# A change to a kernel

A Trainium2 kernel in raw Bass. Each change is traced through the code before it is run; then its result is given, and at the end why.

## The inputs

The reference program's inputs, by name, type and shape:

~~~text
x: float32 [625, 1024]
src: int32 [10000]
dst: int32 [10000]
L0_gnn_W: float32 [1024, 1024]
L0_gnn_b: float32 [1024]
L0_ffn_lin0_w: float32 [1024, 1024]
L0_ffn_lin0_b: float32 [1024]
L0_ffn_swi1_w1: float32 [1024, 1024]
L0_ffn_swi1_b1: float32 [1024]
L0_ffn_swi1_w2: float32 [1024, 1024]
L0_ffn_swi1_b2: float32 [1024]
L0_ffn_gate_w: float32 [8, 1024]
L0_ffn_exp_w1: float32 [8, 1024, 1024]
L0_ffn_exp_w3: float32 [8, 1024, 1024]
L0_ffn_exp_w2: float32 [8, 1024, 1024]
L0_ffn_sh_w1: float32 [1024, 2048]
L0_ffn_sh_w3: float32 [1024, 2048]
L0_ffn_sh_w2: float32 [2048, 1024]
L0_ffn_lin1_w: float32 [1024, 1024]
L0_ffn_lin1_b: float32 [1024]
L0_ffn_swi2_w1: float32 [1024, 1024]
L0_ffn_swi2_b1: float32 [1024]
L0_ffn_swi2_w2: float32 [1024, 1024]
L0_ffn_swi2_b2: float32 [1024]
~~~

## The kernel

This version passes the check below. Parts that the changes do not touch are left out, as marked.

~~~python
import concourse.bass as bass
from concourse import mybir
from contextlib import ExitStack
T = 625
D = 1024
EDGES = 10000
EXPERTS = 8
TOP = 4
P = 128
KC = D // P
TT = 125
NT = T // TT
HT = 314
TP = 2 * HT
EC = EDGES // TT
GROUPS = (40, 40)
BASE = 5120
BIAS = 2048
# ... lines 19 to 21 left out
RING = 4
# ... lines 23 to 26 left out
UNITS_EXPERT = 3 * KC
U_GNN = 0
U_LIN0 = U_GNN + KC
U_SWI1 = U_LIN0 + KC
U_SHA = U_SWI1 + UNITS_UP
U_EXP = U_SHA + UNITS_EXPERT
# ... lines 33 to 36 left out
B_LIN0, B_S1A, B_S1B, B_LIN1, B_S2A, B_S2B = range(6)
def build(nc, x, src, dst, gnn_b, biases, gate, stream, out):
# ... lines 39 to 52 left out
    with ctx:
        def sb(name, shape, dt):
            return ctx.enter_context(nc.sbuf_tensor(name, shape, dt))
        def sem(name):
            return ctx.enter_context(nc.semaphore(name))
# ... lines 58 to 61 left out
        gath = sb("gath", [P, 3 * D + 68], f32)
        yrow = sb("yrow", [P, 3, D], f32)
        raw = sb("raw", [P, RING, D], f32)
        w_hi = sb("w_hi", [P, RING, D], f32r)
        w_lo = sb("w_lo", [P, RING, D], f32r)
        silu = sb("silu", [P, TP], f32)
        prod = sb("prod", [P, 2, TP], f32)
        ident = sb("ident", [P, P], f32)
# ... lines 70 to 73 left out
        dis = sb("dis", [P, NT], f32)
        gnn_bias = sb("gnn_bias", [P, KC], f32)
        ones = sb("ones", [P, 2], f32)
# ... lines 77 to 104 left out
        acc = ctx.enter_context(nc.psum_tensor("acc", [P, 8, 512], f32))
        TPB = 4
        def hl(t, n, w):
            return [t[:, s, 0:n * w].rearrange("p (k w) -> p k w", w=w) for s in range(2)]
        a_hi, a_lo = hl(act_a, KC, TP)
        b_hi, b_lo = hl(act_b, KC, TP)
# ... lines 111 to 113 left out
        c_hi, c_lo = hl(act_x, NT, TP)
        counts = gath[:, 0:NT * TP].rearrange("p (i w) -> p i w", w=TP)
# ... lines 116 to 126 left out
        oh_src = scratch16[:, OHR * 626:OHR * 626 + OHR * HT].rearrange("p (s w) -> p s w", w=HT)
        onehot = yr.bitcast(f16)[:, 0:2 * NT * CAP].rearrange("p (e i c) -> p e i c", e=2, i=NT)
        iota = yr.bitcast(f16)[:, 3776:3776 + TP]
# ... lines 130 to 134 left out
        pw = prod[:, :, :].rearrange("p s w -> p (s w)")
        dst_f = pw[:, 0:EC]
        src_f = pw[:, EC:2 * EC]
        src_m = pw[:, 2 * EC:3 * EC]
# ... lines 139 to 145 stand in the diff
        def halves(t):
            return t.rearrange("p (h n) -> p h n", h=2)
        def back_slot(k):
            return grow[0:TT, k, :] if k < 3 else yrow[0:TT, 0, :]
        def sum_slot(i):
            return yrow[0:TT, 1 + i % 2, :]
# ... lines 152 to 157 stand in the diff
        stage_last = [pw[:, 960 + 128 * n:960 + 128 * n + TP - LAST] for n in range(2)]
        AGG = [(0, 0), (1, 0), (0, 1), (1, 1)] + [(r, q) for r in range(2, NT) for q in range(2)]
        def ysum(m):
            return rows[:, :, :].rearrange("p i d -> p (i d)")[:, m * TP:(m + 1) * TP]
        raw_loaded = [sem(f"raw_loaded{s}") for s in range(RING)]
        hi_split = sem("hi_split")
        lo_split = sem("lo_split")
        unit_done = sem("unit_done")
        const_ready = sem("const_ready")
        ident_zero = sem("ident_zero")
        tri_set = sem("tri_set")
# ... lines 169 to 176 stand in the diff
        counts_hi = sem("counts_hi")
        counts_lo = sem("counts_lo")
        deg_done = sem("deg_done")
        deg_root = sem("deg_root")
        dis_ready = sem("dis_ready")
# ... lines 182 to 203 left out
        ln_lo = sem("ln_lo")
# ... lines 205 to 210 left out
        class Stage:
            def __init__(self, name, base):
                self.base = base
                self.silu = sem(name + "_silu")
# ... lines 215 to 217 left out
        lin0 = Stage("lin0", U_LIN0)
# ... lines 219 to 222 left out
        lin1 = Stage("lin1", U_LIN1)
# ... lines 224 to 305 left out
        def _(sp):
            sp.dma_start(idx_i[0:TT, 0:EC], dst).then_inc(idx_loaded, 16)
            sp.dma_start(idx_i[0:TT, EC:2 * EC], src).then_inc(idx_loaded, 16)
            for i in range(0, NT, 2):
                load_x(sp, i)
            for s in range(RING):
                sp.dma_start(raw[:, s, :], stream[s, :, :]).then_inc(raw_loaded[s], 16)
# ... lines 313 to 316 left out
            def load_four(done, first):
                for s in range(RING):
                    sp.wait_ge(hi_split, done + (s + 1 - RING))
                    sp.wait_ge(lo_split, done + (s + 1 - RING))
# ... lines 321 to 332 left out
        def arrived(eng, u, off):
            s = off % RING
            if isinstance(u, int):
                eng.wait_ge(raw_loaded[s], 16 * ((u + off) // RING + 1))
                if u + off >= RING:
                    eng.wait_ge(unit_done, u + off - RING + 1)
            else:
                eng.wait_ge(raw_loaded[s], u * (16 // RING) + 16 * (off // RING + 1))
                eng.wait_ge(unit_done, u + (off - RING + 1))
            return s
        def split_hi(u, off):
            s = arrived(nc.scalar, u, off)
            nc.scalar.activation(w_hi[:, s, :], raw[:, s, :], ACT.Copy).then_inc(hi_split, 1)
        def split_lo(u, off):
            s = arrived(nc.gpsimd, u, off)
            if isinstance(u, int):
# ... lines 349 to 356 stand in the diff
                      allow_small_or_imprecise_dtypes=True).then_inc(const_ready, 1)
            pool.iota(tok_id[:, :], [[TT, NT]], base=0, channel_multiplier=1,
                      allow_small_or_imprecise_dtypes=True).then_inc(const_ready, 1)
            pool.memset(below[:, :], -float(BASE * BIAS)).then_inc(const_ready, 1)
            pool.memset(ones16[:, :], 1.0).then_inc(const_ready, 1)
            pool.memset(ones[:, :], 1.0).then_inc(const_ready, 1)
            pool.memset(ident[:, :], 0.0).then_inc(ident_zero, 1)
            pool.wait_ge(ident_zero, 1)
            pool.affine_select(out=ident[:, :], in_=ident[:, :], compare_op=ALU.not_equal, fill=1.0, base=0,
                               pattern=[[-1, P]], channel_multiplier=1).then_inc(const_ready, 1)
# ... lines 367 to 372 stand in the diff
                split_lo(U_GNN, m + 3)
            pool.wait_ge(onehot_used, EC)
            pool.wait_ge(gnn_tp, 2 * KC)
# ... lines 376 to 379 left out
            pool.affine_select(out=tri[0:TT, :], in_=tri[0:TT, :], compare_op=ALU.is_gt, fill=0.0, base=0,
                               pattern=[[1, TT]], channel_multiplier=-1).then_inc(tri_set, 1)
            pool.affine_select(out=lower[:, :, :], in_=lower[:, :, :], compare_op=ALU.is_gt, fill=0.0,
                               base=0, pattern=[[1, EXPERTS], [-1, EXPERTS]],
                               channel_multiplier=0).then_inc(tri_set, 1)
            for u in range(U_LIN0, U_SHA):
# ... lines 386 to 463 left out
                                                ).then_inc(back[k], 16)
            for u in range(U_LIN1, UNITS):
                if u + 3 < UNITS:
# ... lines 467 to 472 stand in the diff
            act.activation(rstd[0:TT, 0:1], ones[0:TT, 0:1], ACT.Sqrt)
            def squares(i):
                act.wait_ge(act_chain, i + 1)
                return act.activation(h_hi[0:TT, i, :], rows[0:TT, i, :], ACT.Square, bias=sums[0:TT, 0, i:i + 1],
                                      accum_out=sums[0:TT, 1, i:i + 1])
            for i in range(NT):
                act.wait_ge(x_loaded[i], 32)
                act.activation(h_lo[0:TT, i, :], rows[0:TT, i, :], ACT.Copy, scale=-1.0 / D,
# ... lines 481 to 486 left out
            act.activation(rstd[0:TT, :], mv[0:TT, :, 1], ACT.Sqrt).then_inc(root_ready, 1)
# ... lines 488 to 491 left out
            def xt_high(i):
                for q in range(2):
                    n = 2 * i + q
                    act.wait_ge(xt_done, n + 1)
                    act.activation(a_hi[:, 4 * q:4 * q + 4, i * TT:(i + 1) * TT],
                                   acc[:, XB[n], 0:4 * TT].rearrange("p (k t) -> p k t", k=4),
                                   ACT.Copy).then_inc(xt_hi, 1)
# ... lines 499 to 507 left out
            def h_high(m):
                act.wait_ge(gnn_tp, 2 * m + 1)
                o = slice(m * P, (m + 1) * P)
                act.activation(h_hi[0:TT, 0:4, o], acc[0:TT, 5, :].rearrange("p (i d) -> p i d", d=P),
                               ACT.Copy).then_inc(gnn_hi, 1)
            def h_high_last(m):
# ... lines 514 to 544 stand in the diff
            def root(i):
                act.wait_ge(ln_var, i + 1)
                act.activation(rstd[0:TT, i:i + 1], mv[0:TT, i, 1:2], ACT.Sqrt).then_inc(ln_root, 1)
            def ln_high(i):
                for q in range(2):
                    act.wait_ge(ln_tp, 2 * i + q + 1)
                    act.activation(a_hi[:, 4 * q:4 * q + 4, i * TT:(i + 1) * TT],
                                   acc[:, TPB + (2 * i + q) % 4, 0:500].rearrange("p (k t) -> p k t", k=4),
                                   ACT.Copy).then_inc(ln_hi, 1)
# ... lines 554 to 569 left out
            ln_high(4)
            save_x1(4)
            act.wait_ge(small_loaded, 16)
            def linear_hi(st, o_hi, b, pairs):
# ... lines 574 to 580 stand in the diff
                    split_hi(st.base, 2 * m + 3)
                act.wait_ge(unit_done, st.base + 2 * m + 1)
                if m >= 1:
                    act.wait_ge(st.prod, m)
                kw = {} if b is None else {"bias": bias[:, b, m:m + 1]}
                act.activation(halves(silu[:, :]), acc_dense(0), ACT.Silu, **kw).then_inc(st.silu, 1)
                if st.base + 2 * m + 4 < UNITS:
                    split_hi(st.base, 2 * m + 4)
# ... lines 589 to 595 stand in the diff
                gated_pair(swi1, m, a_hi, B_S1A)
            act.wait_ge(h_copied, KC)
            act.dma_start(h_rows_dram.rearrange("(i p) d -> p i d", p=TT), rows[0:TT, :, :]).then_inc(h_saved, 16)
            for m in range(KC):
                gated_pair(sha, m, b_hi, None)
# ... lines 601 to 603 left out
            def expert_in_hi(e, m):
                act.wait_ge(xe_tp, e * KC + (m + 1))
                act.activation(e_hi[:, m, :], acc[:, TPB + 2 + m % 2, 0:CAP], ACT.Copy).then_inc(xe_hi, 1)
            for m in range(KC):
                split_hi(U_SHA + UNITS_UP, m + 3)
                act.wait_ge(unit_done, U_SHA + UNITS_UP + m + 1)
                if m == 0:
                    act.wait_ge(h_saved, 16)
                act.activation(halves(ysum(m)), acc_dense(m % 2), ACT.Copy).then_inc(sha_y, 1)
                expert_in_hi(0, m)
            def expert(e, nxt):
                base = e * UNITS_EXPERT + U_EXP
                for m in range(KC):
                    split_hi(base, 2 * m + 3)
                    act.wait_ge(unit_done, base + (2 * m + 1))
                    if m >= 1:
                        act.wait_ge(exp.prod, e * KC + m)
                    act.activation(silu[:, 0:CAP], acc[:, 2 * m % 4, 0:CAP], ACT.Silu).then_inc(exp.silu, 1)
                    split_hi(base, 2 * m + 4)
                    act.wait_ge(exp.prod, e * KC + (m + 1))
                    act.activation(g_hi[:, m, :], prod[:, m % 2, 0:CAP], ACT.Copy).then_inc(exp.hi, 1)
                for m in range(KC):
                    split_hi(base, UNITS_UP + m + 3)
                    act.wait_ge(unit_done, base + (UNITS_UP + m + 1))
                    if m >= 2:
                        act.wait_ge(y_tp, e * KC + (m - 1))
                    act.activation(prod[:, m % 2, 0:CAP], acc[:, m % 4, 0:CAP], ACT.Copy).then_inc(yt_copied, 1)
# ... lines 631 to 635 left out
            with act.If(fullest(act) > CAP):
                act.wait_ge(y_tp, EXPERTS * KC)
                with act.Fori(0, OV_ROUNDS) as c:
                    with act.Fori(0, EXPERTS) as e:
                        n = c * EXPERTS + e
                        own = act.value_load(order_i[0:1, bass.ds(e, 1)], min_val=0, max_val=EXPERTS - 1)
                        def load_unit(j, count):
# ... lines 643 to 645 left out
                            act.activation(w_hi[:, OVS, :], ov_raw, ACT.Copy).then_inc(ov_hi, 1)
                            act.wait_ge(ov_unit, count + 1)
                        act.wait_ge(ov_xt, n + 1)
                        for q in range(2):
                            act.activation(e_hi[:, 4 * q:4 * q + 4, 0:OV_SLOTS],
                                           acc[:, TPB + 1 + q, :].rearrange("p (k t) -> p k t", k=4),
                                           ACT.Copy).then_inc(ov_xhi, 1)
                        with act.Fori(0, KC) as m:
                            load_unit(m * 2, n * UNITS_EXPERT + m * 2)
                            load_unit(m * 2 + 1, n * UNITS_EXPERT + m * 2 + 1)
                            act.activation(silu[:, 0:OV_SLOTS], acc[:, 0, 0:OV_SLOTS], ACT.Silu).then_inc(ov_silu, 1)
                            act.wait_ge(ov_prod, n * KC + m + 1)
                            act.activation(g_hi[:, bass.ds(m, 1), 0:OV_SLOTS].rearrange("p m t -> p (m t)"),
                                           prod[:, 0, 0:OV_SLOTS], ACT.Copy).then_inc(ov_ghi, 1)
                        with act.Fori(0, KC) as m:
                            load_unit(m + UNITS_UP, n * UNITS_EXPERT + m + UNITS_UP)
                            act.activation(prod[:, 1, 0:OV_SLOTS], acc[:, 0, 0:OV_SLOTS], ACT.Copy).then_inc(ov_yt, 1)
                act.wait_ge(ov_added, 2 * NT)
            for m in range(KC):
                gated_pair(shb, m, b_hi, None)
            for m in range(KC):
                split_hi(U_SHB + UNITS_UP, m + 3)
# ... lines 668 to 674 stand in the diff
                for r0, r1 in ((0, spread), (spread, TT)):
                    act.dma_start(out_rows[r0:r1, i0:i1, c0:c1], rows[r0:r1, i0:i1, c0:c1]).then_inc(out_saved, 16)
            for m in range(KC):
# ... lines 678 to 687 left out
            store(0, 2, 7 * P, D)
# ... lines 689 to 693 left out
        def _(dve):
            def link(ins):
                chain[1] += 1
                ins.then_inc(chain[0], 1)
                dve.wait_ge(chain[0], chain[1])
            dve.wait_ge(idx_loaded, 32)
# ... lines 700 to 705 left out
            dve.wait_ge(const_ready, 7 + EXPERTS)
            def onehots(j, s):
                dve.tensor_scalar(oh_dst[0:TT, s, :], iota[0:TT, 0:T + 1], dst_f[0:TT, j], None, ALU.is_equal)
                dve.tensor_scalar(oh_src[0:TT, s, :], iota[0:TT, 0:HT], src_m[0:TT, j], src_v[0:TT, j],
                                  ALU.is_equal, ALU.mult).then_inc(onehot_ready, 1)
            def iteration(it, part=range(OHR)):
                for s in part:
                    if isinstance(it, int):
                        if it >= 1:
                            dve.wait_ge(onehot_used, it * OHR + s + 1 - OHR)
                        onehots(slice(it * OHR + s, it * OHR + s + 1), s)
# ... lines 717 to 719 left out
            def decode(g, i):
                if i == 0:
                    dve.wait_ge(onehot_used, sum(GROUPS[:g + 1]))
# ... lines 723 to 745 stand in the diff
                    dve.wait_ge(xt_hi, n + 1)
                    o = slice(4 * q, 4 * q + 4), slice(i * TT, (i + 1) * TT)
                    dve.tensor_tensor(a_lo[:, o[0], o[1]],
                                      acc[:, XB[n], 0:4 * TT].rearrange("p (k t) -> p k t", k=4),
                                      a_hi[:, o[0], o[1]].bitcast(f32), ALU.subtract).then_inc(xt_lo, 1)
            def h_low(m):
                dve.wait_ge(gnn_hi, 2 * m + 1)
                o = slice(m * P, (m + 1) * P)
                dve.tensor_tensor(h_lo[0:TT, 0:4, o], acc[0:TT, 5, :].rearrange("p (i d) -> p i d", d=P),
                                  h_hi[0:TT, 0:4, o].bitcast(f32), ALU.subtract).then_inc(gnn_lo, 1)
            def h_low_last(m):
                dve.wait_ge(gnn_hi, 2 * m + 2)
                o = slice(m * P, (m + 1) * P)
                dve.tensor_tensor(h_lo[0:TT, 4, o], acc[0:TT, H_LAST_BANK[m], 0:P], h_hi[0:TT, 4, o].bitcast(f32),
                                  ALU.subtract).then_inc(gnn_lo, 1)
            dve.memset(a_hi[:, :, T:TP].bitcast(f32), 0.0).then_inc(pads_zero, 1)
            dve.memset(a_lo[:, :, T:TP].bitcast(f32), 0.0).then_inc(pads_zero, 1)
# ... lines 763 to 766 left out
            dve.tensor_scalar(mv[0:TT, :, 1], sums[0:TT, 1, :], 1.0 / D, 1e-5, ALU.mult,
                              ALU.add).then_inc(var_ready, 1)
# ... lines 769 to 771 left out
            dve.tensor_tensor(sums[0:TT, 2, :], sums[0:TT, 0, :], rstd[0:TT, :],
                              ALU.mult).then_inc(shift_ready, 1)
# ... lines 774 to 777 left out
            xt_low(1)
            iteration(8)
            xt_low(2)
# ... lines 781 to 796 stand in the diff
            decode(1, 2)
            decode(1, 3)
            h_low(2)
# ... lines 800 to 805 stand in the diff
            def counts_low(i):
                dve.wait_ge(counts_hi, i + 1)
# ... lines 808 to 823 stand in the diff
            def gathered_rows(n):
                r, q = AGG[n]
                dve.wait_ge(agg_done, n + 1)
                o = rows[0:TT, r, q * 512:(q + 1) * 512]
                dve.scalar_tensor_tensor(out=o, in0=acc[0:TT, n % 4, :], scalar=dis[0:TT, r:r + 1],
                                         in1=o, op0=ALU.mult, op1=ALU.add).then_inc(gnn_x1, 1)
                dve.wait_ge(gnn_x1, n + 1)
                return dve.bn_stats(stats[0:TT, r, q, :], o)
            def ln_normal(i):
                link(dve.bn_aggr(mv[0:TT, i, :], stats[0:TT, i, :, :].rearrange("p h s -> p (h s)")))
                dve.tensor_scalar(mv[0:TT, i, 1:2], mv[0:TT, i, 1:2], 1e-5, None, ALU.add).then_inc(ln_var, 1)
# ... lines 835 to 838 left out
                dve.tensor_scalar(grow[0:TT, i % 3, :], rows[0:TT, i, :], mv[0:TT, i, 0:1], rstd[0:TT, i:i + 1],
                                  ALU.subtract, ALU.mult).then_inc(ln_rows, 1)
            def ln_low(i):
                for q in range(2):
                    dve.wait_ge(ln_hi, 2 * i + q + 1)
                    o = slice(4 * q, 4 * q + 4), slice(i * TT, (i + 1) * TT)
                    dve.tensor_tensor(a_lo[:, o[0], o[1]],
                                      acc[:, TPB + (2 * i + q) % 4, 0:4 * TT].rearrange("p (k t) -> p k t", k=4),
                                      a_hi[:, o[0], o[1]].bitcast(f32), ALU.subtract).then_inc(ln_lo, 1)
# ... lines 848 to 868 left out
            ln_normal(4)
            ln_low(3)
            ln_low(4)
# ... lines 872 to 878 stand in the diff
                dve.wait_ge(unit_done, st.base + 2 * m + 2)
                dve.wait_ge(st.silu, m + 1)
                if tp is not None and m >= 2:
                    dve.wait_ge(tp, m - 1)
                if b is None:
                    dve.tensor_tensor(halves(prod[:, m % 2, :]), acc_dense(1), halves(silu[:, :]),
                                      ALU.mult).then_inc(st.prod, 1)
                else:
                    dve.scalar_tensor_tensor(out=halves(prod[:, m % 2, :]), in0=acc_dense(1),
                                             scalar=bias[:, b, m:m + 1], in1=halves(silu[:, :]),
                                             op0=ALU.add, op1=ALU.mult).then_inc(st.prod, 1)
                if o_lo is not None:
# ... lines 891 to 897 stand in the diff
                dve.wait_ge(h_tp, m + 1)
                if m == 0:
                    dve.wait_ge(x1_saved, 16 * NT)
# ... lines 901 to 903 left out
            for m in range(KC):
                gated_pair(swi1, m, a_hi, a_lo, B_S1B, h_tp)
# ... lines 906 to 910 left out
            def route_scores():
# ... lines 912 to 914 left out
                dve.tensor_tensor(lg[0:TT, :, :], lo, col1[0:TT, :].unsqueeze(2).to_broadcast([TT, NT, EXPERTS]),
                                  ALU.subtract).then_inc(shifted, 1)
# ... lines 917 to 943 left out
            def route_places():
# ... lines 945 to 948 left out
                own = count[0:TT, :].unsqueeze(2).to_broadcast(sq)
# ... lines 950 to 1007 left out
            for m in range(KC):
                gated_pair(sha, m, b_hi, b_lo, None)
                if m == 0:
                    dve.wait_ge(logits_summed, 1)
                    dve.tensor_copy(halves(logits_t), acc[0:EXPERTS, TPB:TPB + 2, 0:HT]).then_inc(logits_copied, 1)
# ... lines 1013 to 1034 left out
            def expert(e, nxt, prev=True):
                base = e * UNITS_EXPERT + U_EXP
                for m in range(KC):
                    dve.wait_ge(unit_done, base + (2 * m + 2))
                    dve.wait_ge(exp.silu, e * KC + (m + 1))
                    dve.tensor_tensor(prod[:, m % 2, 0:CAP], acc[:, (2 * m + 1) % 4, 0:CAP], silu[:, 0:CAP],
                                      ALU.mult).then_inc(exp.prod, 1)
                    dve.wait_ge(exp.hi, e * KC + (m + 1))
                    dve.tensor_tensor(g_lo[:, m, :], prod[:, m % 2, 0:CAP], g_hi[:, m, :].bitcast(f32),
                                      ALU.subtract).then_inc(exp.lo, 1)
# ... lines 1045 to 1056 left out
            def add_back(i):
                for k in range(TOP):
                    dve.wait_ge(back[k], 16 * (i + 1))
                    w = top_w[0:TT, k, i:i + 1]
                    if k == 0:
                        if i >= 2:
                            dve.wait_ge(sum_tp, 2 * (i - 1))
                        dve.tensor_scalar(sum_slot(i), back_slot(k), w, None, ALU.mult).then_inc(back_used, 1)
                    else:
                        dve.wait_ge(back_used, TOP * i + k)
                        dve.scalar_tensor_tensor(out=sum_slot(i), in0=back_slot(k), scalar=w,
                                                 in1=sum_slot(i), op0=ALU.mult,
                                                 op1=ALU.add).then_inc(back_used, 1)
# ... lines 1070 to 1074 left out
            def add_to_sum(bank, i, q, done):
                y = ys[:, 4 * q:4 * q + 4, i * TT:(i + 1) * TT]
                return dve.tensor_tensor(y, y, acc[:, bank, 0:4 * TT].rearrange("p (k t) -> p k t", t=TT),
                                         ALU.add).then_inc(done, 1)
            with dve.If(fullest(dve) > CAP):
# ... lines 1080 to 1085 left out
                with dve.Fori(0, OV_ROUNDS) as c:
                    with dve.Fori(0, EXPERTS) as e:
                        n = c * EXPERTS + e
                        def low_part(count):
                            dve.wait_ge(ov_hi, count + 1)
                            dve.tensor_tensor(w_lo[:, OVS, :], ov_raw, w_hi[:, OVS, :].bitcast(f32),
                                              ALU.subtract).then_inc(ov_lo, 1)
# ... lines 1093 to 1099 left out
                        for q in range(2):
                            dve.wait_ge(ov_xhi, n * 2 + (q + 1))
                            dve.tensor_tensor(e_lo[:, 4 * q:4 * q + 4, 0:OV_SLOTS],
                                              acc[:, TPB + 1 + q, :].rearrange("p (k t) -> p k t", k=4),
                                              e_hi[:, 4 * q:4 * q + 4, 0:OV_SLOTS].bitcast(f32),
                                              ALU.subtract).then_inc(ov_xlo, 1)
                        with dve.Fori(0, KC) as m:
# ... lines 1107 to 1110 left out
                            dve.tensor_tensor(prod[:, 0, 0:OV_SLOTS], acc[:, 1, 0:OV_SLOTS], silu[:, 0:OV_SLOTS],
                                              ALU.mult).then_inc(ov_prod, 1)
# ... lines 1113 to 1115 left out
                            dve.tensor_tensor(at[0], prod[:, 0, 0:OV_SLOTS], at[1].bitcast(f32),
                                              ALU.subtract).then_inc(ov_glo, 1)
# ... lines 1118 to 1129 left out
                for n in range(NT * TOP):
# ... lines 1131 to 1133 left out
                    if k == 0:
                        dve.tensor_scalar(ov_out[0:TT, :], ov_in[0:TT, :], w, None, ALU.mult).then_inc(ov_used, 1)
                    else:
                        dve.wait_ge(ov_used, n)
                        dve.scalar_tensor_tensor(out=ov_out[0:TT, :], in0=ov_in[0:TT, :], scalar=w,
                                                 in1=ov_out[0:TT, :], op0=ALU.mult, op1=ALU.add).then_inc(ov_used, 1)
# ... lines 1140 to 1145 left out
            for m in range(KC):
                gated_pair(shb, m, b_hi, b_lo, None)
# ... lines 1148 to 1151 left out
            for m in range(KC):
                dve.wait_ge(unit_done, U_SHB + UNITS_UP + m + 1)
                if m == 0:
                    dve.wait_ge(sum_used, 2 * NT)
                dve.tensor_tensor(halves(prod[:, m % 2, :]), acc_dense(m % 2), halves(ysum(m)),
                                  ALU.add).then_inc(shb_sum, 1)
# ... lines 1158 to 1164 stand in the diff
                    dve.wait_ge(x1_back, 16)
                r = rows[0:TT, 0:4, m * P:(m + 1) * P]
                dve.tensor_tensor(r, acc[0:TT, TPB + 2 * (m % 2), :].rearrange("p (i d) -> p i d", d=P), r, ALU.add)
                r = rows[0:TT, 4, m * P:(m + 1) * P]
                dve.tensor_tensor(r, tp_tokens(m % 2, 4), r, ALU.add).then_inc(o_rows, 1)
# ... lines 1170 to 1174 left out
            def last_product(h):
                n = slice(h * HT, (h + 1) * HT)
                dve.scalar_tensor_tensor(out=prod[:, 1, n], in0=acc[:, 2 + h, 0:HT], scalar=bias[:, B_S2B, KC - 1:KC],
                                         in1=silu[:, n], op0=ALU.add, op1=ALU.mult).then_inc(swi2.prod, 1)
            def last_rows(h, i0, i1):
                dve.wait_ge(o_tp, KC + h)
                r = rows[0:TT, i0:i1, D - P:D]
                dve.tensor_tensor(r, acc[0:TT, 6 + h, 0:(i1 - i0) * P].rearrange("p (i d) -> p i d", d=P), r,
                                  ALU.add).then_inc(o_rows, 1)
            dve.wait_ge(swi2.silu, KC)
# ... lines 1185 to 1188 left out
            dve.wait_ge(unit_done, UNITS)
# ... lines 1190 to 1192 left out
        def _(pe):
            pe.wait_ge(const_ready, 7 + EXPERTS)
            outs = [acc[0:TT, i, 0:HT] for i in range(NT)]
            def open_counts(g):
                if g >= 1:
                    pe.wait_ge(banks_read, NT * g)
# ... lines 1199 to 1208 left out
            def xt_turn(i):
                pe.wait_ge(xn_ready, i + 1)
                for q in range(2):
# ... lines 1212 to 1214 left out
                    for k in range(4):
                        last = pe.transpose(acc[:, XB[n], k * TT:(k + 1) * TT],
                                            rows[0:TT, i, (4 * q + k) * P:(4 * q + k + 1) * P],
                                            ident[0:TT, 0:TT])
                    last.then_inc(xt_done, 1)
            def products(outs, hi, lo, x_hi, x_lo, first, last):
                for w, xs_ in ((hi, x_hi), (hi, x_lo), (lo, x_hi)):
                    for h, o in enumerate(outs):
                        ins = pe.matmul(o, w, xs_[h], start=(first and w is hi and xs_ is x_hi),
                                        stop=(last and w is lo))
                return ins
            def unit(u, off, x_hi, x_lo, banks, width, ready=None):
                s = off % RING
                if isinstance(u, int):
                    pe.wait_ge(hi_split, u + off + 1)
                    pe.wait_ge(lo_split, u + off + 1)
# ... lines 1231 to 1243 stand in the diff
                pe.wait_ge(hi_split, u + off + 1)
                pe.wait_ge(lo_split, u + off + 1)
                for k in range(KC):
                    if between is not None:
                        between(k)
                    xx = [[t[:, k, h * HT:(h + 1) * HT]] for t in (x_hi, x_lo)]
                    last = products([acc[:, bank, 0:HT]], w_hi[:, s, k * P:(k + 1) * P],
                                    w_lo[:, s, k * P:(k + 1) * P], xx[0], xx[1], k == 0, k == KC - 1)
                return last
            def dense(u, off, x_hi, x_lo, ready=None):
                unit(u, off, x_hi, x_lo, (2 * (off % 2), 2 * (off % 2) + 1), HT, ready)
            def both(hi, lo):
                def ready(k):
                    pe.wait_ge(hi, k + 1)
                    pe.wait_ge(lo, k + 1)
                return ready
            def to_rows(src_t, pair, done):
                for i in range(NT):
                    b = TPB + 2 * pair + (i == 4)
                    last = pe.transpose(acc[0:TT, b, (i % 4) * P:(i % 4) * P + P],
                                        src_t[:, i * TT:(i + 1) * TT], ident[:, :])
                last.then_inc(done, 1)
            def h_turn_first(m):
# ... lines 1267 to 1269 left out
                for i in range(4):
                    last = pe.transpose(acc[0:TT, 5, i * P:(i + 1) * P], stage[:, i * TT:(i + 1) * TT], ident[:, :])
                last.then_inc(gnn_tp, 1)
            def h_turn_last(m):
                pe.wait_ge(gnn_copy, 2 * m + 2 if m < KC - 2 else 2 * KC)
                if H_LAST_BANK[m] == 5:
# ... lines 1276 to 1285 stand in the diff
                pe.wait_ge(gnn_copy, 2 * m - 1)
                half_unit(U_GNN, m, a_hi, a_lo, GNN_BANKS[0], 0, turn_last).then_inc(gnn_half, 1)
                pe.wait_ge(gnn_copy, 2 * m)
                half_unit(U_GNN, m, a_hi, a_lo, GNN_BANKS[1], 1, turn_first).then_inc(unit_done, 1)
# ... lines 1290 to 1297 left out
            batch(8)
            pe.wait_ge(pads_zero, 2)
            pe.wait_ge(xt_lo, 2 * 3)
# ... lines 1301 to 1306 stand in the diff
            gnn_unit(1)
            open_counts(1)
            for it in range(10, 15):
                batch(it)
            gnn_unit(2)
            for it in range(15, 20):
# ... lines 1313 to 1324 stand in the diff
            def aggregate(n):
                r, q = AGG[n]
                if n >= 4:
                    pe.wait_ge(gnn_x1, n - 3)
                if n == 0:
                    pe.wait_ge(gnn_lo, 2 * 4)
                    pe.wait_ge(banks_read, NT * len(GROUPS))
                if n == 2:
                    pe.wait_ge(gnn_lo, 2 * KC)
                o = slice(q * 512, (q + 1) * 512)
                for i in range(NT):
                    if n == 0:
                        pe.wait_ge(counts_lo, i + 1)
                    c = slice(r * TT, (r + 1) * TT)
                    last = products([acc[0:TT, n % 4, :]], c_hi[0:TT, i, c], c_lo[0:TT, i, c],
                                    [h_hi[0:TT, i, o]], [h_lo[0:TT, i, o]], i == 0, i == NT - 1)
                last.then_inc(agg_done, 1)
            def ln_turn(i):
                pe.wait_ge(ln_rows, i + 1)
                for q in range(2):
                    n = 2 * i + q
                    if n >= 4:
                        pe.wait_ge(ln_lo, n - 3)
# ... lines 1348 to 1367 left out
            def linear(st, x_hi, x_lo, first_ready, freed):
                for m in range(KC):
# ... lines 1370 to 1373 left out
                    dense(st.base, m, x_hi, x_lo, first_ready if m == 0 else None)
            def gated(st, x_hi, x_lo, first_ready, after=None, freed=None):
                for m in range(KC):
                    if m >= 1:
                        pe.wait_ge(st.silu, m)
                    elif freed is not None:
                        freed()
                    dense(st.base, 2 * m, x_hi, x_lo, first_ready if m == 0 else None)
                    if m >= 1:
                        pe.wait_ge(st.prod, m)
                    dense(st.base, 2 * m + 1, x_hi, x_lo)
                    if after is not None:
                        after(m)
            pe.wait_ge(ln_lo, 2 * 3)
            pe.wait_ge(gnn_x1, len(AGG) - 1)
# ... lines 1389 to 1402 stand in the diff
                    pe.wait_ge(h_copied, m - 1)
                to_rows(prod[:, m % 2, :], m % 2, h_tp)
            gated(swi1, b_hi, b_lo, both(lin0.hi, lin0.lo), lambda m: h_turn(m - 1) if m >= 1 else None,
                  lambda: pe.wait_ge(lin0.lo, KC - 1))
            h_turn(KC - 1)
            def sha_extra(m):
                if m == 0:
                    pe.wait_ge(gate_split, 2)
                    pe.wait_ge(h_copied, KC)
                    outs = [acc[:, TPB + h, 0:HT] for h in range(2)]
                    for k in range(KC):
                        xx = [[t[:, k, h * HT:(h + 1) * HT] for h in range(2)] for t in (a_hi, a_lo)]
                        last = products(outs, gate_hi[:, k * P:(k + 1) * P], gate_lo[:, k * P:(k + 1) * P],
                                        xx[0], xx[1], k == 0, k == KC - 1)
# ... lines 1417 to 1457 left out
            for m in range(KC):
                if m >= 2:
                    pe.wait_ge(sha_y, m - 1)
                elif m == 0:
                    pe.wait_ge(sha.silu, KC)
# ... lines 1463 to 1476 left out
            def expert(e, nxt):
                base = e * UNITS_EXPERT + U_EXP
# ... lines 1479 to 1484 left out
                for j in range(UNITS_UP):
                    m = j // 2
                    if m >= 2:
                        pe.wait_ge(exp.silu if j % 2 == 0 else exp.prod, e * KC + (m - 1))
                    unit(base, j, e_hi, e_lo, (j % 4,), WIDTHS[e], in_ready if j == 0 else None)
                for m in range(KC):
                    if m >= 4:
                        pe.wait_ge(yt_copied, e * KC + (m - 3))
                    elif m == 0:
                        pe.wait_ge(exp.silu, e * KC + KC)
# ... lines 1495 to 1605 left out
def kernel(**inputs):
# ... lines 1607 to 1612 left out
    def pairs(a, b):
# ... lines 1614 to 1616 left out
    halves = []
# ... lines 1618 to 1644 left out
~~~

## The check

Each version is built for the chip and then run in the instruction-level simulator with its race detector on. The run must end, and the outputs must be finite and agree with the reference within bounds. A version can fail by a data race, a semaphore race, a deadlock, NaN or inf, wrong values, a read of memory that it has not written, or a refusal by the build. The simulator fills memory that was never written with NaN and refuses most reads of bytes that still belong to an earlier tile. The race detector takes semaphore waits and drains, with what follows from them, as order. Queue order serves between TensorE's matmuls and transposes, except in the row-tile case below; on another engine it does not order a compute instruction's write after an earlier compute instruction's read, whatever the distance. It also counts as data races, when nothing orders them, two engines on one PSUM bank and 32-partition quadrant, reads included; two matmuls from different row tiles of one tiling mode into one bank and quadrant; and two Pool instructions in which different Q7 cores both read or both write the same 16 partitions, the cores being counted from each operand's start partition. A wait on an engine's compute instruction covers its earlier compute instructions. Most reads of SBUF or PSUM bytes last written under another tensor's name are refused, padding included.

## Change 1, to the kernel above

~~~diff
--- before.py
+++ after.py
@@ -139,7 +139,8 @@
         src_v = pw[:, 3 * EC:4 * EC]
         idx_i = pw[:, 4 * EC:6 * EC].bitcast(i32)
         upper_i = [silu[:, 0:HT].bitcast(i32), pw[:, 6 * EC:6 * EC + HT].bitcast(i32)]
-        lower_c = silu[:, HT:2 * HT]
+        self_hot = gath[:, 0:NT * HT // 2].bitcast(bf16).rearrange("p (i w) -> p i w", w=HT)
+        ident16 = gath[:, 800:800 + P // 2].bitcast(bf16)
         below = pw[:, 800:800 + HT // 2].bitcast(bf16)
         def acc_dense(s):
             return acc[:, 2 * s:2 * s + 2, 0:HT]
@@ -152,6 +153,8 @@
         XB = (5, 6, 7, 5, 6, 7, 5, 7, 5, 7)
         XB_LAST = (None, None, None, 0, 1, 2, 3, 5, 6, 7)
         GNN_BANKS = (6, 7)
+        LIN0_PAIRS = (0, 1, 3, 2, 0, 1, 3, 2)
+        LIN1_PAIRS = (0, 1) * 4
         H_LAST_BANK = (5, 5, 5, 5, 5, 5, 7, 6)
         LAST = (NT - 1) * TT
         stage = yr[:, 2208:2208 + LAST]
@@ -169,8 +172,11 @@
         idx_loaded = sem("idx_loaded")
         x_loaded = [sem(f"x_loaded{i}") for i in range(NT)]
         small_loaded = sem("small_loaded")
+        self_ready = sem("self_ready")
         onehot_ready = sem("onehot_ready")
         onehot_used = sem("onehot_used")
+        upper_ready = sem("upper_ready")
+        high_copied = sem("high_copied")
         counts_read = sem("counts_read")
         banks_read = sem("banks_read")
         gnn_b_loaded = sem("gnn_b_loaded")
@@ -349,8 +355,11 @@
                 nc.gpsimd.wait_ge(hi_split, u + off + 1)
             else:
                 nc.gpsimd.wait_ge(hi_split, u + (off + 1))
-            nc.gpsimd.tensor_tensor(w_lo[:, s, :], raw[:, s, :], w_hi[:, s, :].bitcast(f32),
-                                    ALU.subtract).then_inc(lo_split, 1)
+            for c0 in (0, D // 2):
+                c = slice(c0, c0 + D // 2)
+                last = nc.gpsimd.tensor_tensor(w_lo[:, s, c], raw[:, s, c], w_hi[:, s, c].bitcast(f32),
+                                               ALU.subtract)
+            last.then_inc(lo_split, 1)
         @block.gpsimd
         def _(pool):
             pool.iota(iota[:, :], [[1, TP]], base=0, channel_multiplier=0,
@@ -367,6 +376,21 @@
             pool.memset(slot_tok[:, :], 0).then_inc(const_ready, 1)
             for r in range(EXPERTS):
                 pool.memset(place_last[:, r:r + 1], float(WIDTHS[r] - 1)).then_inc(const_ready, 1)
+            pool.memset(self_hot[:, :, :], 0.0).then_inc(self_ready, 1)
+            pool.wait_ge(const_ready, 7)
+            pool.tensor_copy(ident16[:, :], ident[:, :]).then_inc(self_ready, 1)
+            pool.wait_ge(self_ready, 1)
+            for i in range(NT):
+                if i * TT < HT:
+                    pool.affine_select(out=self_hot[0:TT, i, :], in_=self_hot[0:TT, i, :], compare_op=ALU.not_equal,
+                                       fill=1.0, base=i * TT, pattern=[[-1, HT]],
+                                       channel_multiplier=1).then_inc(self_ready, 1)
+                if i * TT < HT < (i + 1) * TT:
+                    pool.wait_ge(self_ready, i + 3)
+                if (i + 1) * TT > HT:
+                    pool.affine_select(out=self_hot[0:TT, i, :], in_=self_hot[0:TT, i, :], compare_op=ALU.not_equal,
+                                       fill=float(BASE), base=i * TT - HT, pattern=[[-1, HT]],
+                                       channel_multiplier=1).then_inc(self_ready, 1)
             for o in range(3):
                 split_lo(0, o)
             for m in range(KC):
@@ -467,6 +491,7 @@
                     split_lo(u // RING * RING, u % RING + 3)
         @block.scalar
         def _(act):
+            act.wait_ge(idx_loaded, 32)
             for i in range(1, NT, 2):
                 load_x(act, i)
             act.wait_ge(const_ready, 5)
@@ -514,31 +539,40 @@
                 act.wait_ge(gnn_tp, 2 * m + 2)
                 act.activation(h_hi[0:TT, 4, m * P:(m + 1) * P], acc[0:TT, H_LAST_BANK[m], 0:P],
                                ACT.Copy).then_inc(gnn_hi, 1)
+            def counts_high(i):
+                act.activation(c_hi[0:TT, i, :], counts[0:TT, i, :], ACT.Copy,
+                               scale=dis[0:TT, i:i + 1]).then_inc(counts_hi, 1)
             for m in range(KC):
                 split_hi(U_GNN, m + 3)
-                if m == 5:
-                    act.wait_ge(deg_done, 1)
-                    act.activation(dis[0:TT, :], acc[0:TT, 4, 0:NT], ACT.Sqrt).then_inc(deg_root, 1)
-                    act.wait_ge(dis_ready, 1)
-                    for i in range(NT):
-                        act.activation(c_hi[0:TT, i, :], counts[0:TT, i, :], ACT.Copy,
-                                       scale=dis[0:TT, i:i + 1]).then_inc(counts_hi, 1)
-                        if i == 1:
-                            h_high_last(m - 2)
-                elif m >= 2:
+                if m >= 2:
                     h_high_last(m - 2)
                 act.wait_ge(gnn_half, m + 1)
                 if m >= 1:
                     act.wait_ge(gnn_tp, 2 * m - 1)
                 act.activation(stage[:, 0:HT], acc[:, GNN_BANKS[0], 0:HT], ACT.Identity,
                                bias=gnn_bias[:, m:m + 1]).then_inc(gnn_copy, 1)
+                if m == 0:
+                    for i in range(NT):
+                        act.wait_ge(upper_ready, i + 1)
+                        act.activation(counts[0:TT, i, HT:TP], upper_i[i % 2][0:TT, :],
+                                       ACT.Copy).then_inc(high_copied, 1)
+                if m == 5:
+                    act.wait_ge(deg_done, 1)
+                    act.activation(dis[0:TT, :], acc[0:TT, 4, 0:NT], ACT.Sqrt).then_inc(deg_root, 1)
                 if m >= 1:
                     h_high(m - 1)
+                if m == 5:
+                    act.wait_ge(dis_ready, 1)
+                    counts_high(0)
+                    counts_high(1)
                 act.wait_ge(unit_done, U_GNN + m + 1)
                 act.activation(stage[:, HT:LAST], acc[:, GNN_BANKS[1], 0:LAST - HT], ACT.Identity,
                                bias=gnn_bias[:, m:m + 1])
                 act.activation(stage_last[m % 2], acc[:, GNN_BANKS[1], LAST - HT:HT], ACT.Identity,
                                bias=gnn_bias[:, m:m + 1]).then_inc(gnn_copy, 1)
+                if m == 5:
+                    for i in range(2, NT):
+                        counts_high(i)
             h_high_last(KC - 2)
             h_high(KC - 1)
             h_high_last(KC - 1)
@@ -574,7 +608,7 @@
                 for m in range(KC):
                     split_hi(st.base, m + 3)
                     act.wait_ge(unit_done, st.base + m + 1)
-                    act.activation(halves(o_hi[:, m, :]), acc_dense(m % pairs), ACT.Identity,
+                    act.activation(halves(o_hi[:, m, :]), acc_dense(pairs[m]), ACT.Identity,
                                    bias=bias[:, b, m:m + 1]).then_inc(st.hi, 1)
             def gated_pair(st, m, o_hi, b, last=False):
                 if st.base + 2 * m + 3 < UNITS:
@@ -589,7 +623,7 @@
                 if o_hi is not None:
                     act.wait_ge(st.prod, m + 1)
                     act.activation(o_hi[:, m, :], prod[:, m % 2, :], ACT.Copy).then_inc(st.hi, 1)
-            linear_hi(lin0, b_hi, B_LIN0, 4)
+            linear_hi(lin0, b_hi, B_LIN0, LIN0_PAIRS)
             act.wait_ge(gate_loaded, 16)
             act.activation(gate_hi, gate_raw, ACT.Copy).then_inc(gate_split, 1)
             for m in range(KC):
@@ -668,7 +702,7 @@
                 act.wait_ge(shb_sum, m + 1)
                 act.activation(a_hi[:, m, :], prod[:, m % 2, :], ACT.Copy).then_inc(shb_dhi, 1)
             act.dma_start(rows[0:TT, :, :], x1_dram.rearrange("(i p) d -> p i d", p=TT)).then_inc(x1_back, 16)
-            linear_hi(lin1, b_hi, B_LIN1, 2)
+            linear_hi(lin1, b_hi, B_LIN1, LIN1_PAIRS)
             out_rows = out.rearrange("(i p) d -> p i d", p=TT)
             spread = TT // 16 * 16
             def store(i0, i1, c0, c1):
@@ -723,23 +757,21 @@
                 v = acc[0:TT, i, 0:HT]
                 upper = upper_i[i % 2][0:TT, :]
                 low, high = counts[0:TT, i, 0:HT], counts[0:TT, i, HT:TP]
-                link(dve.tensor_scalar(upper, v, 1.0 / BASE, -0.5 + 2.0 ** -6, ALU.mult, ALU.add))
                 if g == 0:
+                    if i >= 2:
+                        dve.wait_ge(high_copied, i - 1)
+                    dve.tensor_scalar(upper, v, 1.0 / BASE, -0.5 + 2.0 ** -6, ALU.mult,
+                                      ALU.add).then_inc(upper_ready, 1)
+                    dve.wait_ge(upper_ready, i + 1)
                     dve.scalar_tensor_tensor(out=low, in0=upper, scalar=-float(BASE), in1=v,
                                              op0=ALU.mult, op1=ALU.add).then_inc(banks_read, 1)
-                    link(dve.tensor_scalar(high, upper, float(BIAS * len(GROUPS)), None, ALU.add))
-                    own = counts[0:TT, i, i * TT:(i + 1) * TT]
-                    link(dve.tensor_tensor(own, own, ident[0:TT, 0:TT], ALU.add))
                 else:
-                    dve.scalar_tensor_tensor(out=lower_c[0:TT, :], in0=upper, scalar=-float(BASE),
-                                             in1=v, op0=ALU.mult, op1=ALU.add).then_inc(banks_read, 1)
-                    dve.wait_ge(banks_read, NT * g + i + 1)
-                    dve.tensor_tensor(low, low, lower_c[0:TT, :], ALU.add)
-                    last = dve.tensor_tensor(high, high, upper, ALU.add)
-                    if g == len(GROUPS) - 1:
-                        last.then_inc(counts_read, 1)
-                    else:
-                        link(last)
+                    link(dve.tensor_scalar(upper, v, 1.0 / BASE, -0.5 + 2.0 ** -6, ALU.mult, ALU.add))
+                    link(dve.scalar_tensor_tensor(out=v, in0=upper, scalar=-float(BASE), in1=v,
+                                                  op0=ALU.mult, op1=ALU.add))
+                    dve.tensor_tensor(low, low, v, ALU.add).then_inc(banks_read, 1)
+                    dve.scalar_tensor_tensor(out=high, in0=high, scalar=float(BIAS * len(GROUPS)), in1=upper,
+                                             op0=ALU.add, op1=ALU.add).then_inc(counts_read, 1)
             def xt_low(i):
                 for q in range(2):
                     n = 2 * i + q
@@ -781,16 +813,16 @@
             iteration(9)
             xt_low(3)
             xt_low(4)
-            for i in range(4):
+            for i in range(NT):
                 decode(0, i)
             h_low(0)
-            decode(0, 4)
             for it in range(10, 16):
                 iteration(it)
             h_low_last(0)
             h_low(1)
             for it in range(16, 20):
                 iteration(it)
+            dve.wait_ge(high_copied, NT)
             decode(1, 0)
             decode(1, 1)
             h_low_last(1)
@@ -800,6 +832,7 @@
             decode(1, 4)
             h_low_last(2)
             h_low(3)
+            h_low_last(3)
             dve.wait_ge(deg_root, 1)
             dve.reciprocal(dis[0:TT, :], dis[0:TT, :]).then_inc(dis_ready, 1)
             dve.wait_ge(dis_ready, 1)
@@ -808,16 +841,16 @@
                 dve.scalar_tensor_tensor(out=c_lo[0:TT, i, :], in0=counts[0:TT, i, :], scalar=dis[0:TT, i:i + 1],
                                          in1=c_hi[0:TT, i, :].bitcast(f32), op0=ALU.mult,
                                          op1=ALU.subtract).then_inc(counts_lo, 1)
+            h_low(4)
             counts_low(0)
             counts_low(1)
-            h_low_last(3)
             counts_low(2)
             counts_low(3)
+            h_low_last(4)
             counts_low(4)
-            for m in range(4, 7):
-                h_low(m)
-                if m < 6:
-                    h_low_last(m)
+            h_low(5)
+            h_low_last(5)
+            h_low(6)
             def tp_tokens(pair, i):
                 b = TPB + 2 * pair + (i == 4)
                 return acc[0:TT, b, (i % 4) * P:(i % 4) * P + P]
@@ -872,7 +905,7 @@
             def linear_lo(st, o_hi, o_lo, b, pairs):
                 for m in range(KC):
                     dve.wait_ge(st.hi, m + 1)
-                    dve.scalar_tensor_tensor(out=halves(o_lo[:, m, :]), in0=acc_dense(m % pairs),
+                    dve.scalar_tensor_tensor(out=halves(o_lo[:, m, :]), in0=acc_dense(pairs[m]),
                                              scalar=bias[:, b, m:m + 1], in1=halves(o_hi[:, m, :].bitcast(f32)),
                                              op0=ALU.add, op1=ALU.subtract).then_inc(st.lo, 1)
             def gated_pair(st, m, o_hi, o_lo, b, tp=None):
@@ -891,7 +924,7 @@
                     dve.wait_ge(st.hi, m + 1)
                     dve.tensor_tensor(o_lo[:, m, :], prod[:, m % 2, :], o_hi[:, m, :].bitcast(f32),
                                       ALU.subtract).then_inc(st.lo, 1)
-            linear_lo(lin0, b_hi, b_lo, B_LIN0, 4)
+            linear_lo(lin0, b_hi, b_lo, B_LIN0, LIN0_PAIRS)
             dve.wait_ge(gate_split, 1)
             dve.tensor_tensor(gate_lo, gate_raw, gate_hi.bitcast(f32), ALU.subtract).then_inc(gate_split, 1)
             def h_rows(m):
@@ -1158,7 +1191,7 @@
                 dve.wait_ge(shb_dhi, m + 1)
                 dve.tensor_tensor(a_lo[:, m, :], prod[:, m % 2, :], a_hi[:, m, :].bitcast(f32),
                                   ALU.subtract).then_inc(shb_dlo, 1)
-            linear_lo(lin1, b_hi, b_lo, B_LIN1, 2)
+            linear_lo(lin1, b_hi, b_lo, B_LIN1, LIN1_PAIRS)
             def out_rows(m):
                 dve.wait_ge(o_tp, m + 1)
                 if m == 0:
@@ -1231,13 +1264,13 @@
                 else:
                     pe.wait_ge(hi_split, u + (off + 1))
                     pe.wait_ge(lo_split, u + (off + 1))
-                outs = [acc[:, b, 0:width] for b in banks]
-                for k in range(KC):
-                    if ready is not None:
-                        ready(k)
-                    xx = [[t[:, k, h * width:(h + 1) * width] for h in range(len(banks))] for t in (x_hi, x_lo)]
-                    last = products(outs, w_hi[:, s, k * P:(k + 1) * P], w_lo[:, s, k * P:(k + 1) * P],
-                                    xx[0], xx[1], k == 0, k == KC - 1)
+                for h, b in enumerate(banks):
+                    for k in range(KC):
+                        if ready is not None and h == 0:
+                            ready(k)
+                        xx = [[t[:, k, h * width:(h + 1) * width]] for t in (x_hi, x_lo)]
+                        last = products([acc[:, b, 0:width]], w_hi[:, s, k * P:(k + 1) * P],
+                                        w_lo[:, s, k * P:(k + 1) * P], xx[0], xx[1], k == 0, k == KC - 1)
                 last.then_inc(unit_done, 1)
             def half_unit(u, off, x_hi, x_lo, bank, h, between=None):
                 s = off % RING
@@ -1276,10 +1309,21 @@
                     pe.wait_ge(gnn_lo, 2 * m + 1)
                 pe.transpose(acc[0:TT, H_LAST_BANK[m], 0:P], stage_last[m % 2][:, 0:TT],
                              ident[:, :]).then_inc(gnn_tp, 1)
+            def degrees(k):
+                if k == 0:
+                    pe.wait_ge(counts_read, NT)
+                for n in range(k * NT * NT // KC, (k + 1) * NT * NT // KC):
+                    r, i = divmod(n, NT)
+                    last = pe.matmul(acc[0:TT, 4, r:r + 1], counts[0:TT, i, r * TT:(r + 1) * TT], ones[0:TT, 0:1],
+                                     start=(i == 0), stop=(i == NT - 1))
+                if k == KC - 1:
+                    last.then_inc(deg_done, 1)
             def gnn_unit(m):
                 def turn_last(k):
                     if k == 4 and m >= 2:
                         h_turn_last(m - 2)
+                    if m == 5:
+                        degrees(k)
                 def turn_first(k):
                     if k == 1:
                         h_turn_first(m - 1)
@@ -1301,6 +1345,9 @@
             half_unit(U_GNN, 0, a_hi, a_lo, GNN_BANKS[0], 0).then_inc(gnn_half, 1)
             xt_turn(3)
             xt_turn(4)
+            pe.wait_ge(self_ready, NT + 3)
+            for i in range(NT):
+                pe.matmul(outs[i], ident16[0:TT, 0:TT], self_hot[0:TT, i, :], start=False, stop=False)
             batch(9, closes=True)
             pe.wait_ge(xt_lo, 2 * NT)
             half_unit(U_GNN, 0, a_hi, a_lo, GNN_BANKS[1], 1).then_inc(unit_done, 1)
@@ -1313,12 +1360,6 @@
                 batch(it, closes=it == 19)
             gnn_unit(3)
             gnn_unit(4)
-            pe.wait_ge(counts_read, NT)
-            for r in range(NT):
-                for i in range(NT):
-                    last = pe.matmul(acc[0:TT, 4, r:r + 1], counts[0:TT, i, r * TT:(r + 1) * TT], ones[0:TT, 0:1],
-                                     start=(i == 0), stop=(i == NT - 1))
-            last.then_inc(deg_done, 1)
             gnn_unit(5)
             gnn_unit(6)
             gnn_unit(7)
@@ -1389,14 +1430,17 @@
             half_unit(U_LIN0, 0, a_hi, a_lo, 0, 0)
             half_unit(U_LIN0, 1, a_hi, a_lo, 2, 0)
             ln_turn(4)
+            pe.wait_ge(ln_lo, 2 * 4)
+            half_unit(U_LIN0, 2, a_hi, a_lo, 6, 0)
             pe.wait_ge(ln_lo, 2 * NT)
             pe.wait_ge(gnn_x1, len(AGG))
             half_unit(U_LIN0, 0, a_hi, a_lo, 1, 1).then_inc(unit_done, 1)
             half_unit(U_LIN0, 1, a_hi, a_lo, 3, 1).then_inc(unit_done, 1)
-            for m in range(2, KC):
+            half_unit(U_LIN0, 2, a_hi, a_lo, 7, 1).then_inc(unit_done, 1)
+            for m in range(3, KC):
                 if m >= 4:
                     pe.wait_ge(lin0.lo, m - 3)
-                unit(U_LIN0, m, a_hi, a_lo, (2 * (m % 4), 2 * (m % 4) + 1), HT)
+                unit(U_LIN0, m, a_hi, a_lo, (2 * LIN0_PAIRS[m], 2 * LIN0_PAIRS[m] + 1), HT)
             def h_turn(m):
                 pe.wait_ge(swi1.prod, m + 1)
                 if m >= 2:
~~~

### Trace

1. Hunks in order.
   - `self_hot` (gath words 0:785 as bf16 [5,314]) and `ident16` (gath 800:864) are added; `lower_c` goes.
   - `LIN0_PAIRS`, `LIN1_PAIRS` and three semaphores are added.
   - `split_lo` is cut into two 512-column Pool ops with one increment.
   - Pool builds `self_hot`.
   - ACT waits `idx_loaded` 32 before its x loads.
   - The ACT gnn loop copies the high counts at m=0 and handles degrees and counts_high later at m=5.
   - `linear_hi` and `linear_lo` take tuples.
   - `decode` is rewritten and the DVE order changed.
   - `unit` becomes bank-outer.
   - `degrees(k)` moves inside gnn_unit(5).
   - Self matmuls are added before batch(9).
   - lin0 unit 2 is run in halves in banks 6 and 7.

2. Pool build. const_ready order is iota 1, tok_id 2, below 3, ones16 4, ones 5, ident 6, slot_tok 7, places 8 to 15. `wait_ge(const_ready, 7)` therefore covers the finished ident. self_ready: memset 1, tensor_copy 2, wait 1. i=0 gives 3, i=1 gives 4, i=2 (250<314) gives 5. Since 250<314<375, `wait_ge(self_ready, i + 3)` is 5, which orders the second in-place select on row 2, giving 6. i=3 gives 7 and i=4 gives 8. PE waits NT+3 = 8. All operands start at partition 0, so each Q7 core keeps to its own partitions.

3. Values. For i=1 the select fills where 125+p−j=0, so j=125+p gets 1. The upper form gives j=i*125+p−314, filled with 5120 = 5·2^10, exact in bf16. The product with identity adds 1 or BASE to `outs[i]`, with start=False on open groups. Largest v is about 5001·5120 − 2048·5120 = 15,119,360, below 2^24. The low part is at most 5001, and 5001/5120 − 0.4844 = 0.492 < 0.5, so rounding stays down. The old `own` addition is replaced in full.

4. Does `counts` overwrite `self_hot` or `ident16` too early? counts spans gath 0:3140. decode(0,0) waits `onehot_used` 40, the last of batch(9), issued after the self matmuls on PE; that wait covers them. ACT's write of the high half waits `upper_ready`, which follows it. Could one-hot data already live in gath? counts is live during iterations 10 to 19, so the one-hot buffers cannot lie there. Other early users on left-out lines are not visible.

5. decode g=0. i=0 writes upper_i[0], upper_ready 1, wait 1, low, banks_read 1. i=2 waits high_copied 1, which is ACT's copy of i=0. DVE's own read by low(0) is covered by the upper_ready 2 wait in i=1. i=4 waits 3, i.e. copy i=2. Before decode(1,0), `high_copied` NT covers ACT, and onehot_used 80 implies later DVE onehot instructions finished, covering low(4)'s read of upper_i[0].

6. decode g=1. The first link orders upper, and covers the g=0 writes to low. The second link orders the PSUM write of `v` in fp32, with one PSUM input, legal for VectorE. Then low+v increments banks_read. high becomes (−2048+h0)+4096+(−2048+h1) = h0+h1. The final op reads upper_i[i%2]; decode(1,2) rewrites slot 0 after the links of decode(1,1), which cover that read. PE opens counts(1) at banks_read 5 and aggregates at 10, so the totals match.

7. Does the m=0 exchange deadlock? ACT posts gnn_copy 1 after gnn_half 1, then waits upper_ready 1..5. PE reaches batch(9) without needing gnn_copy 2 or unit_done; xt_high(3) and (4) precede the loop on ACT as far as printed order suggests. DVE's high_copied waits are served by the same ACT loop. Then half 1 of unit 0 gives unit_done 1. No cycle.

8. degrees. n ranges are 0:3, 3:6, up to 21:25, covering 25 products; groups r run one after another in bank 4. half_unit's group is in bank 6, so a start clears nothing of it. At k=0, counts_read 5 needs decode(1,4), preceded by h_low(2) with gnn_hi 5, which ACT gives at m=3. DVE last touches bank 4 before counts_read 5.

9. m=5 cycle check. PE half 0 waits gnn_copy 9; h_turn_last(3) at k=4 needs gnn_lo 7 (h_low(3), gnn_hi 7 from m=4). ACT's h_high_last(3) gives gnn_hi 8; DVE's h_low_last(3), now before the deg_root wait, gives gnn_lo 8, which a bank-5 turn may need. h_turn_first(4) gives gnn_tp 9. ACT then posts gnn_copy 11, reads deg_done, posts deg_root and h_high(4) = gnn_hi 9. DVE posts dis_ready, h_low(4) = gnn_lo 9. ACT does counts_high 0 and 1, then unit_done 6, then 2 to 4. At m=6 h_turn_last(4) needs gnn_lo 9, present; h_low_last(4) gives 10 for the next turn, and counts_low(4) needs counts_hi 5, already posted. The chain runs through.

10. split_lo. Both halves write w_lo[:, s]; the single increment is on the later one, and a wait on it covers the first. hi_split is waited before both.

11. `unit`. Each bank's eight k steps start at k=0 and stop at k=7; ready(k) runs for all k in h=0, hence before h=1. Expert units have one bank and are unchanged. The increment is on the last product.

12. lin0 banks. Unit 2 half 0 writes bank 6 after ln_lo 8; ln_turn(3) used n=6,7, banks 6 and 7, whose DVE reads are ln_lo 7 and 8. Its 314 tokens lie in i=0..2, ready. Weights are off 2: hi_split 11 comes from the gnn loop at m=7, and slot 10%4=2 needs unit_done 7. Unit 3 uses pair 2 (banks 4,5) after ln_lo 10, freeing ln_turn(4). m=4..7 use pairs 0,1,3,2 after lin0.lo 1..4, each the previous user of that pair. Both readers index `pairs[m]` alike. m=7 now ends in banks 4 and 5, used by to_rows: `both(lin0.hi, lin0.lo)` reaches lo 8 before swi1 finishes unit 0. LIN1_PAIRS equals m%2.

13. ACT's idx_loaded wait is fed by two sp DMAs issued first; it closes.

14. No fault appears on the printed lines. The riskiest access is counts written over self_hot and ident16, closed by `dve.wait_ge(onehot_used, sum(GROUPS[:g + 1]))` behind batch(9). The forecast is a pass, with residual doubt from left-out lines: early users of gath and the turn waits.

Verdict before the run: it passes the check (chance of passing: 87 in 100).

### Result

The version passed the check. It also gave the right result on a Trainium2 chip.

## Why change 1 passed

A near version deadlocked:

~~~text
DeadlockException: Deadlock detected!
simulate(): machine quiescent with 22 timeline(s) still parked — deadlock:
  core 0 I-1655: parked on SemWait { wait: SyncWait { sync_type: semaphore, id: 120, ant_name: Some("upper_ready"), wait_mode: sem_ge_imm, wait_value: Some(5), wait_reg: None }, receive_overhead_ns: 8 }
  core 0 I-3094: parked on SemWait { wait: SyncWait { sync_type: semaphore, id: 143, ant_name: Some("gnn_hi"), wait_mode: sem_ge_imm, wait_value: Some(1), wait_reg: None }, receive_overhead_ns: 7 }
[cut]
~~~

From that version to this one:

~~~diff
--- before.py
+++ after.py
@@ -814,8 +814,7 @@
             xt_low(3)
             xt_low(4)
-            for i in range(4):
+            for i in range(NT):
                 decode(0, i)
             h_low(0)
-            decode(0, 4)
             for it in range(10, 16):
                 iteration(it)
~~~

The place most likely to break is the new exchange at m == 0. ACT posts `gnn_copy` 1 and then stays in a loop of `act.wait_ge(upper_ready, i + 1)`, up to 5. Only after that loop can it reach `h_high(0)` at m = 1, the first increment of `gnn_hi`. DVE's `h_low(0)` waits `gnn_hi` 1. All five `decode(0, i)` must therefore stand on DVE's queue before `h_low(0)`, and `for i in range(NT): decode(0, i)` puts them there.

Inside the loop, decode i = 4 waits `high_copied` 3. ACT posts that after `upper_ready` 3, so the two engines advance in turn.

The near version ran `range(4)`, then `h_low(0)`, then `decode(0, 4)`. DVE stopped at `gnn_hi` 1 and ACT at `upper_ready` 5, each needing what the other would issue only later in its own queue. The message shows both values: I-1655 is likely ACT's fifth wait and I-3094 likely DVE's `h_low(0)`.

The unchanged kernel had that order too, but there ACT took nothing from `decode(0, 4)` at m = 0.

The deciding rule comes from the code: each engine's waits block its own later instructions. The chip run also gave the right result. The near version on a chip: not run.

The trace in hindsight. The forecast was right. Step 7 came closest to deciding it: it found the ACT wait for `upper_ready` 1..5 and wrote "No cycle". It showed that PE and the `high_copied` waits do not block, but never placed `decode(0, 4)` against `h_low(0)`, whose `gnn_hi` 1 comes only after ACT's loop. The conclusion is true and the deciding order is missing from it.



Step 7 ("as far as printed order suggests") and step 4 (no one-hot buffer in `gath`) rested partly on left-out lines. The pass settles both for the simulator, with early users of `gath` and the turn waits.

To carry over. When an engine's loop gains waits on another engine's results, list what the first engine posts only after that loop, and check that the second engine waits for none of it before its last feeding instruction.
